# A change to a kernel

A Trainium2 kernel in raw Bass. Each change is traced through the code before it is run; then its result is given, and at the end why.

## The inputs

The reference program's inputs, by name, type and shape:

~~~text
L0_attn_X: float32 [2, 1024, 256]
L0_attn_ln_g: float32 [256]
L0_attn_ln_b: float32 [256]
L0_attn_Wq: float32 [256, 256]
L0_attn_bq: float32 [256]
L0_attn_Wk: float32 [256, 256]
L0_attn_bk: float32 [256]
L0_attn_Wv: float32 [256, 256]
L0_attn_bv: float32 [256]
L0_attn_Wo: float32 [256, 256]
L0_attn_bo: float32 [256]
L0_ffn_U: float32 [8, 256, 64]
L0_ffn_V: float32 [8, 64, 256]
L0_ffn_W1: float32 [256, 256]
L0_ffn_b1: float32 [256]
L0_ffn_W2: float32 [256, 8]
L0_ffn_b2: float32 [8]
~~~

## The kernel

This version passes the check below. Parts that the changes do not touch are left out, as marked.

~~~python
from contextlib import ExitStack
import concourse.bass as bass
from concourse import mybir
ALU = mybir.AluOpType
ACT = mybir.ActivationFunctionType
AX = mybir.AxisListType
F32 = mybir.dt.float32
BF16 = mybir.dt.bfloat16
I32 = mybir.dt.int32
P = 128
HEADS = 16
DH = 16
HPG = 4
VW = 32
CHUNK = 512
TPC = CHUNK // P
LN_EPS = 1e-5
MASKED = -1e30
RSQRT_MAGIC = float(0x5F3759DF)
DVE_RING, ACT_RING = 4, 3
STACKS = 4
PROBS = 3
TERMS, PARTS = 6, 3
ROWS = TERMS * DH
RES = 3
def max_units(tiles):
    units = []
    for t in range(tiles):
        for k0 in range(0, (t + 1) * P, CHUNK):
            w = min(CHUNK, (t + 1) * P - k0)
            n = 4 if w == P else 2 if w == 2 * P else 1
            units += [(t, k0, w, tuple(range(j, j + n)), k0 + w == (t + 1) * P) for j in range(0, HPG, n)]
    return units
def block_units(tiles, g, c):
    mine = [u for u, unit in enumerate(max_units(tiles)) if unit[0] // TPC == c]
    if g == c == 0:
        mine.sort(key=lambda u: max_units(tiles)[u][3][-1] >= HPG // 2)
    return mine
def score_steps(tiles):
    return [(c, kt, max(kt * P, c * CHUNK), kt == TPC * (c + 1) - 1)
            for c in range(tiles // TPC) for kt in range(TPC * (c + 1))]
# ... lines 42 to 67 left out
    def target(k):
        for (k0, n0), (k1, n1) in zip(course, course[1:]):
            if k < k1:
                return n0 + (n1 - n0) * (k - k0) / (k1 - k0)
        return len(todo)
# ... lines 73 to 95 left out
    for ev in order:
# ... lines 97 to 107 left out
def woven(*lists):
    at = sorted(((i + 0.5) / len(l), n, i) for n, l in enumerate(lists) for i in range(len(l)))
    return [lists[n][i] for _, n, i in at]
def program_order(batches, groups, tiles, parts):
    C = tiles // TPC
    ks, pairs = range(parts), range(0, tiles, 2)
    def chunk_tiles(c):
        return range(c * TPC, (c + 1) * TPC)
    def begin(b, c):
        return ([("xt", b, c, k) for k in ks] + [("qk", b, m, c, w) for m in ks for w in range(2)]
                + [("stack", b, 0, c)])
    def residual(b, c):
        return [("ot", b, c, k) for k in ks] + [
            ("r1", b, t) for t in pairs if t in chunk_tiles(c)] + [("ln2", b, c * TPC, TPC)]
    def mixture(b, c):
        return ([("x1t", b, c, k) for k in ks], [("h", b, c, k) for k in ks] + [("lg", b, c), ("weigh", b, c)])
    def maps(b, c):
        ts = chunk_tiles(c)
        o = [[("vx", b, t)] * (t in ts) + [("avt", b, t - 1)] * (t - 1 in ts) + [("u", b, t - 2)] * (t - 2 in ts)
             for t in range(ts[0], ts[-1] + 3)]
        return [e for part in o for e in part]
# ... lines 129 to 161 left out
        ot, (r4, r6, n) = res[1][:parts], res[1][parts:]
# ... lines 163 to 172 left out
def block_kernel(nc, x, vecs, rows, wq, wk, wv, wo, w1, w2, vt, ut, out):
    NB, S, D = x.shape
    T = S // P
    C = S // CHUNK
    KC = D // P
    E = w2.shape[1]
    ER = vt.shape[1]
    RC = ER // P
    G = HEADS // HPG
    units, steps = max_units(T), score_steps(T)
    U, ST = len(units), len(steps)
# ... lines 184 to 188 left out
    with ExitStack() as ctx:
        def sb(name, shape, dt=F32):
            return ctx.enter_context(nc.sbuf_tensor(name, shape, dt))
        def sem(name):
            return ctx.enter_context(nc.semaphore(name))
# ... lines 194 to 204 left out
        ident_b = sb("ident_b", [P, P], BF16)
# ... lines 206 to 215 left out
        mx = sb("mx", [P, 2, C, C, HPG, TPC])
        mres = sb("mres", [P, HPG, TPC])
        mhl = sb("mhl", [P, 2, PARTS, HPG, TPC], BF16)
        mrow = sb("mrow", [PARTS * HPG * TPC, 2, P], BF16)
# ... lines 220 to 227 left out
        lg = sb("lg", [P, C, TPC, E])
# ... lines 229 to 233 left out
        avx = sb("avx", [P, 2, ER])
        avt = sb("avt", [P, 2, ER])
        o_sb = y = x1
        early_x, early_xh = ([qk_raw[:, w, c, 0:TPC * D].rearrange("p (t d) -> p t d", d=D) for c in range(C)] for w in range(2))
        xt = pr[2][:].rearrange("p (c k) s -> p c k s", c=C)
        ps = ctx.enter_context(nc.psum_tensor("ps", [P, 8, CHUNK], F32))
        values_bank = ps[:, DVE_RING + ACT_RING, :]
        s_cols = sem("s_cols")
        s_flat = sem("s_flat")
        s_bv = sem("s_bv")
        s_w = {n: sem(f"s_w_{n}") for n in ("qk", "v", "o", "1", "2", "vt", "ut")}
        s_early = sem("s_early")
        s_x = [sem(f"s_x{i}") for i in range(T // 2)]
        s_ident = sem("s_ident")
        s_mask = sem("s_mask")
        s_one_minus = sem("s_one_minus")
        s_minus = sem("s_minus")
        s_ones = sem("s_ones")
        s_bo = sem("s_bo")
        s_dve = sem("s_dve")
        s_eps = sem("s_eps")
        s_variance = sem("s_variance")
        s_log = sem("s_log")
        s_root = sem("s_root")
        s_xh = sem("s_xh")
        s_act_full = sem("s_act_full")
        s_act_free = sem("s_act_free")
        s_dve_full = sem("s_dve_full")
        s_dve_free = sem("s_dve_free")
        s_high = sem("s_high")
        s_mid = sem("s_mid")
        s_low = sem("s_low")
        s_stack = [[[sem(f"s_stack{i}_{c}_{h}") for h in range(2)] for c in range(C)] for i in range(STACKS)]
        s_split = sem("s_split")
        s_rows = [sem(f"s_rows{i}") for i in range(2)]
        s_causal = sem("s_causal")
        s_value = sem("s_value")
        s_drain = sem("s_drain")
        s_x1 = sem("s_x1_done")
        s_logits = sem("s_logits")
        s_weighed = sem("s_weighed")
        s_y = sem("s_y")
        s_out = sem("s_out")
        def count(*kinds):
            return {ev: n + 1 for n, ev in enumerate(e for e in order if e[0] in kinds)}
        n_act = count("xt", "v", "score", "ot", "x1t", "h", "avt")
        n_dve = count("qk", "fold", "max", "rows", "turn", "r1", "lg", "vx", "u")
        n_high, n_part = count("qk"), count("part")
        n_weigh = count("weigh")
        n_variance = count("ln1", "r1", "u")
        n_root = {ev: n + 1 for n, ev in enumerate(quick)}
        def normalised(kind):
            done = [e for e in order if e[0] == kind]
            return {ev: sum(e[3] for e in done[:n + 1]) for n, ev in enumerate(done)}
        n_ln1, n_ln2, n_ln3 = normalised("ln1"), normalised("ln2"), normalised("ln3")
        n_logits = count("lg")
        n_split, n_rows = count("split"), count("rows")
        n_value, n_drain = count("value"), count("drain")
        on_diagonal = [s for s, (c, kt, q0, _) in enumerate(steps) if q0 == kt * P]
        n_causal = {ev: n + 1 for n, ev in enumerate(e for e in order if e[0] == "value" and e[3] in on_diagonal)}
        LOADS = 16 * 6
        first_unit, first_of_half = set(), {}
        for g in range(G):
            for c in range(C):
                mine = block_units(T, g, c)
                first_unit.add((g, mine[0]))
                for h in range(2):
                    u = next(u for u in mine if any(j // 2 == h for j in units[u][3]))
                    first_of_half.setdefault((g, u), []).append(h)
        def act_bank(ev):
            return ps[:, DVE_RING + (n_act[ev] - 1) % ACT_RING, :]
        def dve_bank(ev):
            return ps[:, (n_dve[ev] - 1) % DVE_RING, :]
        def probs(b, g, s):
            return pr[(n_value["value", b, g, s] - 1) % PROBS]
        def xh(b, c):
            return early_xh[c] if b else pr[0][:, 2 * c:2 * c + 2].rearrange("p h (t d) -> p (h t) d", d=D)
        def stored(b):
            return sum(ev[1] < b for ev in n_ln3)
        def part(w, c, n):
            return parts(w, c)[:, n]
        def parts(w, c):
            return qk_raw[:, w, c].bitcast(BF16).rearrange("p (n m s) -> p n m s", n=PARTS, m=KC)
        def stack_of(b, g):
            return (b * G + g) % STACKS
        def last_step(c):
            return [s for s in range(ST) if steps[s][0] == c][-1]
        def span(c):
            return slice(c * CHUNK, (c + 1) * CHUNK)
        def tile(t):
            return slice(t * P, (t + 1) * P)
        block = ctx.enter_context(nc.Block())
        @block.sync
        def _(sp):
            def weight(dst, src, name):
                sp.dma_start(dst, src.rearrange("(k p) n -> p k n", p=P)).then_inc(s_w[name], 16)
            for ev in order:
                kind, b = ev[:2]
                if kind == "load":
                    for i in range(T // 2):
                        if b and i == 0:
                            sp.wait_ge(s_x1, n_ln2["ln2", b - 1, (C - 1) * TPC, TPC])
                        sp.dma_start(x_in[:, 2 * i:2 * i + 2, :], x_v[b, :, 2 * i:2 * i + 2, :]).then_inc(s_x[i], 16)
                        if b == 0 and i == 1:
                            sp.dma_start(cols[:], vecs.rearrange("p (v k) -> p v k", v=5)).then_inc(s_cols, 16)
                            weight(w_qk[:, :, 0, :], wq, "qk")
                            weight(w_qk[:, :, 1, :], wk, "qk")
                    if b == 0:
                        sp.dma_start(flat[:], rows.partition_broadcast(P)).then_inc(s_flat, 16)
                        weight(w_v[:], wv, "v")
                        for k in range(KC):
                            sp.dma_start(bv[:, k:k + 1], rows[k * P:(k + 1) * P].rearrange("(p o) -> p o", o=1)).then_inc(s_bv, 16)
                if kind == "early":
                    for g in range(G):
                        for c in range(C):
                            for h in range(2):
                                sp.wait_ge(s_stack[g][c][h], LOADS * b)
                    for c in range(C):
                        sp.dma_start(early_x[c], x_v[b, :, c * TPC:(c + 1) * TPC, :]).then_inc(s_early, 16)
                if kind == "stack":
                    _, _, g, c = ev
                    n = b * G + g
                    if n >= STACKS:
                        sp.wait_ge(s_value, n_value["value", *divmod(n - STACKS, G), ST - 1])
                    q, k = stq[stack_of(b, g)], stk[stack_of(b, g)]
                    for i in range(2):
                        head = slice((2 * g + i) * DH, (2 * g + i + 1) * DH)
                        heads = slice(2 * i, 2 * i + 2)
                        q_parts = parts(0, c)[head].rearrange("p n m s -> p n (m s)")
                        k_parts = parts(1, c)[head].rearrange("p n m s -> p n (m s)")
                        made = ((s_high, n_high["qk", b, KC - 1, c, 1]), (s_mid, n_part["part", b, KC - 1, c, 1]),
                                (s_low, n_part["part", b, KC - 1, c, 1]))
                        for part_of_q, row, terms in ((0, 0, 3), (1, 3 * DH, 2), (2, 5 * DH, 1)):
                            sp.wait_ge(*made[part_of_q])
                            q_rows, k_row = slice(row, row + terms * DH), (5 * DH, 3 * DH, 0)[part_of_q]
                            k_rows = slice(k_row, k_row + (part_of_q + 1) * DH)
                            same = q_parts[:, part_of_q:part_of_q + 1].to_broadcast([DH, terms, KC * CHUNK])
                            sp.dma_start(q[q_rows, c, heads], same).then_inc(s_stack[stack_of(b, g)][c][i], 16)
                            sp.dma_start(k[k_rows, c, heads], k_parts[:, 0:part_of_q + 1]).then_inc(s_stack[stack_of(b, g)][c][i], 16)
                    if n == 0 and c == C - 1:
                        weight(w_o[:], wo, "o")
                        weight(w_1[:], w1, "1")
                        weight(w_2[:], w2, "2")
                        weight(v_t[:], vt, "vt")
                        weight(u_t[:], ut, "ut")
                if kind == "rows":
                    _, _, g, c = ev
                    if (b, g, c) != (0, 0, 0):
                        sp.wait_ge(s_dve_free, n_dve[ev])
                        sp.dma_start(stq[stack_of(b, g)][ROWS:ROWS + PARTS, c], mrow[:, c, :]).then_inc(s_rows[c], 16)
                if kind == "ln3":
                    _, _, t, n = ev
                    sp.wait_ge(s_y, n_ln3[ev])
                    sp.dma_start(out_v[b, :, t:t + n, :], y[:, t:t + n, :]).then_inc(s_out, 16)
            sp.wait_ge(s_out, 16 * stored(NB))
        @block.gpsimd
        def _(pool):
            pool.memset(minus[:], -1.0).then_inc(s_one_minus, 1)
            pool.memset(eps[:], LN_EPS).then_inc(s_eps, 1)
            pool.memset(ident[:], 0.0).then_inc(s_ident, 1)
            pool.wait_ge(s_ident, 1)
            pool.affine_select(out=ident[:], in_=ident[:], compare_op=ALU.not_equal, fill=1.0, base=0,
                               pattern=[[-1, P]], channel_multiplier=1).then_inc(s_ident, 1)
            pool.memset(ident_b[:], 0.0).then_inc(s_mask, 1)
            pool.memset(mask[:], 0.0).then_inc(s_mask, 1)
            pool.wait_ge(s_mask, 2)
            pool.affine_select(out=ident_b[:], in_=ident_b[:], compare_op=ALU.not_equal, fill=1.0, base=0,
                               pattern=[[-1, P]], channel_multiplier=1).then_inc(s_mask, 1)
            pool.affine_select(out=mask[:], in_=mask[:], compare_op=ALU.is_ge, fill=MASKED, base=0,
                               pattern=[[-1, P]], channel_multiplier=1).then_inc(s_mask, 1)
            pool.memset(va[:, :, :, DH:], 1.0).then_inc(s_ones, 1)
            for ev in order:
                kind, b = ev[:2]
                if kind == "bo":
                    pool.wait_ge(s_dve_free, n_dve["fold", 0])
                    pool.wait_ge(s_x[ev[2] // 2], 16 * (b + 1))
                    if b == 0 and ev[2] % TPC == 0:
                        pool.wait_ge(s_xh, ev[2] + TPC)
                    for t in range(ev[2], ev[2] + 2):
                        pool.tensor_tensor(x_in[:, t, :], x_in[:, t, :], flat[:, D:2 * D], ALU.add).then_inc(s_bo, 1)
                if kind == "part":
                    _, _, m, c, w = ev
                    pool.wait_ge(s_mid, n_part[ev])
                    pool.tensor_tensor(part(w, c, 2)[:, m], res[:, n_part[ev] % RES], part(w, c, 1)[:, m],
                                       ALU.subtract).then_inc(s_low, 1)
                if kind == "value" and ev in n_causal:
                    _, _, g, s = ev
                    q0 = steps[s][2]
                    blk = probs(b, g, s)[:, :, q0 % CHUNK:q0 % CHUNK + P]
                    pool.wait_ge(s_act_free, n_act["score", b, g, s, HPG - 1])
                    pool.affine_select(out=blk, in_=blk, compare_op=ALU.is_ge, fill=0.0, base=0,
                                       pattern=[[0, HPG], [1, P]], channel_multiplier=-1).then_inc(s_causal, 1)
        @block.scalar
        def _(act):
            nc.scalar.preload_act_table_set("natural_log_exp_and_others")
            act.wait_ge(s_one_minus, 1)
            def constant_rows(i):
                nc.scalar.activation(stk[i][ROWS:ROWS + PARTS].rearrange("p c h s -> p (c h s)").bitcast(F32),
                                     minus[ROWS:ROWS + PARTS, :].bitcast(F32).to_broadcast([PARTS, C * HPG * CHUNK // 2]),
                                     ACT.Copy).then_inc(s_minus, 1)
            constant_rows(0)
            for ev in order:
                kind, b = ev[:2]
                if ev in n_root:
                    first, second = root[:, n_root[ev] - 1, 0, :ev[3]], root[:, n_root[ev] - 1, 1, :ev[3]]
                    before = {"ln1": ev, "ln2": ("r1", b, ev[2] + ev[3] - 2), "ln3": ("u", b, ev[2] + ev[3] - 1)}[kind]
                    act.wait_ge(s_eps, 1)
                    act.wait_ge(s_variance, n_variance[before])
                    nc.scalar.activation(first, mv[:, ev[2]:ev[2] + ev[3], 1], ACT.Ln, bias=eps[:, 0:1]).then_inc(s_log, 1)
                    act.wait_ge(s_log, n_root[ev])
                    nc.scalar.activation(second, first, ACT.Exp, scale=-0.5).then_inc(s_root, 1)
                    if ev == quick[0]:
                        constant_rows(1)
                        act.wait_ge(s_cols, 16)
                if kind == "v" and b == 0 and ev[2] in (0, 2):
                    constant_rows(2 + ev[2] // 2)
                if kind in ("xt", "ot", "x1t", "h"):
                    _, _, c, k = ev
                    act.wait_ge(s_act_full, n_act[ev])
                    if kind == "xt":
                        ins = nc.scalar.activation(xt[:, c, k, :], act_bank(ev), ACT.Identity,
                                                   scale=cols[:, 0, k:k + 1], bias=cols[:, 1, k:k + 1])
                    elif kind == "h":
                        ins = nc.scalar.activation(h_t[:, k, :], act_bank(ev), ACT.Relu, bias=cols[:, 4, k:k + 1])
                    else:
                        ins = nc.scalar.activation((o_t if kind == "ot" else x1_t)[:, k, :], act_bank(ev), ACT.Copy)
                    ins.then_inc(s_act_free, 1)
                if ev == ("rows", 0, 0, 0):
                    act.wait_ge(s_dve_free, n_dve[ev])
                    act.dma_start(stq[0][ROWS:ROWS + PARTS, 0], mrow[:, 0, :]).then_inc(s_rows[0], 16)
                if kind == "v":
                    t = ev[2]
                    act.wait_ge(s_act_full, n_act[ev])
                    nc.scalar.activation(va[:, t:t + 2, :, 0:DH], act_bank(ev).rearrange("p (t h d) -> p t h d", t=2, h=HEADS),
                                         ACT.Copy).then_inc(s_act_free, 1)
                if kind == "qk":
                    _, _, m, c, w = ev
                    act.wait_ge(s_dve_full, n_dve[ev])
                    nc.scalar.activation(part(w, c, 0)[:, m], dve_bank(ev),
                                         ACT.Identity, bias=cols[:, 2 + w, m:m + 1]).then_inc(s_high, 1)
                if kind == "part":
                    _, _, m, c, w = ev
                    act.wait_ge(s_dve_free, n_dve["qk", b, m, c, w])
                    nc.scalar.activation(part(w, c, 1)[:, m], res[:, n_part[ev] % RES], ACT.Copy).then_inc(s_mid, 1)
                if kind == "score":
                    _, _, g, s, j = ev
                    c, kt, q0, _ = steps[s]
                    n = n_value["value", b, g, s]
                    if j == 0 and n > PROBS:
                        act.wait_ge(s_value, n - PROBS)
                    act.wait_ge(s_act_full, n_act[ev])
                    nc.scalar.activation(probs(b, g, s)[:, j, q0 - c * CHUNK:], act_bank(ev)[:, q0 - c * CHUNK:],
                                         ACT.Exp, scale=DH ** -0.5).then_inc(s_act_free, 1)
                if kind == "drain":
                    _, _, g, c = ev
                    act.wait_ge(s_value, n_value["value", b, g, last_step(c)])
                    n = n_drain[ev]
                    if n > 2:
                        before = [e for e in order if e[0] == "drain"][n - 3]
                        act.wait_ge(s_dve_full, n_dve["turn", *before[1:]])
                    nc.scalar.activation(av_raw[:, n % 2, :], values_bank, ACT.Copy).then_inc(s_drain, 1)
                if kind == "weigh":
                    c = ev[2]
                    act.wait_ge(s_logits, n_logits["lg", b, c])
                    nc.scalar.activation(le[:, c], lg[:, c], ACT.Exp).then_inc(s_weighed, 1)
                if kind == "avt":
                    t = ev[2]
                    act.wait_ge(s_act_full, n_act[ev])
                    if t >= 2:
                        act.wait_ge(s_dve_full, n_dve["u", b, t - 2])
                    nc.scalar.activation(avt[:, t % 2, :], act_bank(ev), ACT.Copy).then_inc(s_act_free, 1)
        @block.vector
        def _(dve):
            done = [0]
            def link(ins):
                done[0] += 1
                ins.then_inc(s_dve, 1)
                dve.wait_ge(s_dve, done[0])
            def refine_rstd(ts, ev):
                first = root[:, n_root[ev] - 1, 1, :len(ts)]
                v, t, i = (nv[:, n, :len(ts)] for n in range(3))
                span_ = slice(ts[0], ts[-1] + 1)
                link(nc.vector.tensor_scalar(v, mv[:, span_, 1], LN_EPS, None, ALU.add))
                dve.wait_ge(s_root, n_root[ev])
                link(nc.vector.tensor_tensor(t, first, first, ALU.mult))
                link(nc.vector.scalar_tensor_tensor(i, t, -0.5, v, ALU.mult, ALU.mult))
                link(nc.vector.scalar_tensor_tensor(rstd[:, span_], i, 1.5, first, ALU.add, ALU.mult))
            def make_rstd(ts):
                v, i, yy, t = (nv[:, n, :len(ts)] for n in range(4))
                span_ = slice(ts[0], ts[-1] + 1)
                link(nc.vector.tensor_scalar(v, mv[:, span_, 1], LN_EPS, None, ALU.add))
                link(nc.vector.tensor_scalar(i.bitcast(I32), v.bitcast(I32), 1, None, ALU.logical_shift_right))
                link(nc.vector.tensor_scalar(yy.bitcast(I32), i.bitcast(I32), -1.0, RSQRT_MAGIC, ALU.mult, ALU.add))
                for step in range(3):
                    link(nc.vector.tensor_tensor(t, yy, yy, ALU.mult))
                    link(nc.vector.scalar_tensor_tensor(i, t, -0.5, v, ALU.mult, ALU.mult))
                    dst = rstd[:, span_] if step == 2 else yy
                    link(nc.vector.scalar_tensor_tensor(dst, i, 1.5, yy, ALU.add, ALU.mult))
            def statistics(ts, src, ev):
                for t in ts:
                    if kind == "ln1" and b == 0 and t % 2 == 0:
                        dve.wait_ge(s_x[t // 2], 16)
                    ins = nc.vector.bn_stats(st6[:, t, :], src[:, t - ts[0], :])
                link(ins)
                for t in ts:
                    ins = nc.vector.bn_aggr(mv[:, t, :], st6[:, t, :])
                ins.then_inc(s_variance, 1)
                dve.wait_ge(s_variance, n_variance[ev])
            def normalise(ts, dst, src, sem_, ev):
                if ev in n_root:
                    refine_rstd(ts, ev)
                else:
                    make_rstd(ts)
                for t in ts:
                    nc.vector.tensor_scalar(dst[:, t - ts[0], :], src[:, t - ts[0], :], mv[:, t, 0:1], rstd[:, t:t + 1],
                                            ALU.subtract, ALU.mult).then_inc(sem_, 1)
            for ev in order:
                kind, b = ev[:2]
                if kind == "ln1":
                    _, _, t, n = ev
                    if b:
                        dve.wait_ge(s_early, 16 * C * b)
                    c = t // TPC
                    src = early_x[c] if b else x_in[:, t:t + n]
                    statistics(range(t, t + n), src, ev)
                    normalise(range(t, t + n), xh(b, c), src, s_xh, ev)
                if kind == "qk":
                    _, _, m, c, w = ev
                    if n_high[ev] == 1:
                        dve.wait_ge(s_cols, 16)
                        dve.wait_ge(s_flat, 16)
                    dve.wait_ge(s_high, n_high[ev])
                    if n_high[ev] > RES:
                        dve.wait_ge(s_low, n_high[ev] - RES)
                    nc.vector.scalar_tensor_tensor(
                        res[:, n_high[ev] % RES], dve_bank(ev), cols[:, 2 + w, m:m + 1],
                        part(w, c, 0)[:, m], ALU.add, ALU.subtract).then_inc(s_dve_free, 1)
                if kind == "fold":
                    dve.wait_ge(s_flat, 16)
                    dve.wait_ge(s_dve_full, n_dve[ev])
                    nc.vector.tensor_tensor(flat[:, D:2 * D], dve_bank(ev)[:, 0:D], flat[:, D:2 * D], ALU.add).then_inc(s_dve_free, 1)
                if kind == "max":
                    _, _, g, u = ev
                    t, k0, w, heads, _ = units[u]
                    dve.wait_ge(s_dve_full, n_dve[ev])
                    if (g, u) in first_unit and b * G + g >= 2:
                        dve.wait_ge(s_split, n_split["split", *divmod(b * G + g - 2, G), t // TPC])
                    dst = mx[:, g % 2, t // TPC, k0 // CHUNK, heads[0]:heads[-1] + 1, t % TPC]
                    src = dve_bank(ev)[:, 0:len(heads) * w].rearrange("p (h k) -> p h k", k=w)
                    nc.vector.tensor_reduce(dst, src, AX.X, ALU.max).then_inc(s_dve_free, 1)
                    last_max = n_dve[ev]
                if kind == "split":
                    _, _, g, c = ev
                    dve.wait_ge(s_dve_free, last_max)
                    whole = mx[:, g % 2, c, 0]
                    if c:
                        link(nc.vector.tensor_tensor(whole, mx[:, g % 2, c, 0], mx[:, g % 2, c, 1], ALU.max))
                    if b * G + g:
                        dve.wait_ge(s_dve_full, n_dve["rows", *divmod(b * G + g - 1, G), c])
                    link(nc.vector.tensor_copy(mhl[:, c, 0], whole))
                    link(nc.vector.tensor_tensor(mres[:], whole, mhl[:, c, 0], ALU.subtract))
                    link(nc.vector.tensor_copy(mhl[:, c, 1], mres[:]))
                    nc.vector.tensor_tensor(mhl[:, c, 2], mres[:], mhl[:, c, 1], ALU.subtract).then_inc(s_split, 1)
                if kind == "rows":
                    _, _, g, c = ev
                    dve.wait_ge(s_dve_full, n_dve[ev])
                    if b * G + g:
                        dve.wait_ge(s_rows[c], 16 * (b * G + g))
                    nc.vector.tensor_copy(mrow[:, c, :], dve_bank(ev)[0:PARTS * HPG * TPC, 0:P]).then_inc(s_dve_free, 1)
                if kind == "turn":
                    _, _, g, c = ev
                    dve.wait_ge(s_dve_full, n_dve[ev])
                    if b and g == 0 and c == 0:
                        dve.wait_ge(s_out, 16 * stored(b))
                    o4 = dve_bank(ev).rearrange("p (t h v) -> p t h v", t=TPC, h=HPG)
                    link(nc.vector.reciprocal(rs[:], o4[:, :, :, DH]))
                    nc.vector.tensor_tensor(
                        o_sb[:, c * TPC:(c + 1) * TPC, g * HPG * DH:(g + 1) * HPG * DH].rearrange(
                            "p t (h d) -> p t h d", h=HPG),
                        o4[:, :, :, 0:DH], rs[:].unsqueeze(3).to_broadcast([P, TPC, HPG, DH]),
                        ALU.mult).then_inc(s_dve_free, 1)
                if kind == "r1":
                    t = ev[2]
                    dve.wait_ge(s_dve_full, n_dve[ev])
                    dve.wait_ge(s_bo, b * T + t + 2)
                    nc.vector.tensor_tensor(x_in[:, t:t + 2, :], dve_bank(ev).rearrange("p (t d) -> p t d", t=2),
                                            x_in[:, t:t + 2, :], ALU.add).then_inc(s_dve_free, 1)
                    dve.wait_ge(s_dve_free, n_dve[ev])
                    statistics((t, t + 1), x_in[:, t:t + 2], ev)
                if kind == "ln2":
                    normalise(range(ev[2], ev[2] + ev[3]), x1[:, ev[2]:ev[2] + ev[3]], x_in[:, ev[2]:ev[2] + ev[3]], s_x1, ev)
                if kind == "lg":
                    c = ev[2]
                    dve.wait_ge(s_dve_full, n_dve[ev])
                    b2 = flat[:, 2 * D:].unsqueeze(1).to_broadcast([P, TPC, E])
                    nc.vector.tensor_tensor(lg[:, c], dve_bank(ev)[:, 0:TPC * E].rearrange("p (t e) -> p t e", t=TPC), b2,
                                            ALU.add).then_inc(s_dve_free, 1)
                    dve.wait_ge(s_dve_free, n_dve[ev])
                    link(nc.vector.tensor_reduce(sm[:, c], lg[:, c], AX.X, ALU.max))
                    nc.vector.tensor_tensor(lg[:, c], lg[:, c], sm[:, c].unsqueeze(2).to_broadcast([P, TPC, E]),
                                            ALU.subtract).then_inc(s_logits, 1)
                if kind == "alpha":
                    c = ev[2]
                    dve.wait_ge(s_weighed, n_weigh["weigh", b, c])
                    link(nc.vector.tensor_reduce(sm[:, c], le[:, c], AX.X, ALU.add))
                    link(nc.vector.reciprocal(sm[:, c], sm[:, c]))
                    link(nc.vector.tensor_tensor(alpha[:, c], le[:, c], sm[:, c].unsqueeze(2).to_broadcast([P, TPC, E]),
                                                 ALU.mult))
                if kind == "vx":
                    t = ev[2]
                    dve.wait_ge(s_dve_full, n_dve[ev])
                    if t >= 2:
                        dve.wait_ge(s_act_full, n_act["avt", b, t - 2])
                    nc.vector.tensor_tensor(
                        avx[:, t % 2, :].rearrange("p (e r) -> p e r", e=E),
                        dve_bank(ev).rearrange("p (e r) -> p e r", e=E),
                        alpha[:, t // TPC, t % TPC, :].unsqueeze(2).to_broadcast([P, E, ER // E]),
                        ALU.mult).then_inc(s_dve_free, 1)
                if kind == "u":
                    t = ev[2]
                    dve.wait_ge(s_dve_full, n_dve[ev])
                    nc.vector.tensor_tensor(x1[:, t, :], dve_bank(ev)[:, 0:D], x1[:, t, :], ALU.add).then_inc(s_dve_free, 1)
                    dve.wait_ge(s_dve_free, n_dve[ev])
                    statistics((t,), x1[:, t:t + 1], ev)
                if kind == "ln3":
                    normalise(range(ev[2], ev[2] + ev[3]), y[:, ev[2]:ev[2] + ev[3]], x1[:, ev[2]:ev[2] + ev[3]], s_y, ev)
        @block.tensor
        def _(pe):
            def take_act(ev):
                if n_act[ev] > ACT_RING:
                    pe.wait_ge(s_act_free, n_act[ev] - ACT_RING)
                return act_bank(ev)
            def take_dve(ev):
                if n_dve[ev] > DVE_RING:
                    pe.wait_ge(s_dve_free, n_dve[ev] - DVE_RING)
                return dve_bank(ev)
            def weights(name, b, n=16):
                if b == 0:
                    pe.wait_ge(s_w[name], n)
            def turn(bank, src, k, sem_=None, done=0):
                for i in range(TPC):
                    if sem_ is not None:
                        pe.wait_ge(sem_, done - TPC + 1 + i)
                    last = nc.tensor.transpose(bank[:, tile(i)], src[:, i, tile(k)], ident[:])
                return last
            def product(out_, lhs, rhs, n, copied=None):
                for k in range(n):
                    if copied:
                        pe.wait_ge(s_act_free, n_act[copied(k)])
                    last = nc.tensor.matmul(out_, lhs(k), rhs(k), start=(k == 0), stop=(k == n - 1))
                return last
            def turn_over(bank, n):
                for _ in range(n):
                    nc.tensor.matmul(bank, ident_b[:], ident_b[:].unsqueeze(1).to_broadcast([P, TPC, P]),
                                     start=True, stop=True)
# ... lines 689 to 691 left out
            for ev in order:
                kind, b = ev[:2]
                if kind in ("xt", "ot", "x1t"):
# ... lines 695 to 700 left out
                    if kind == "ot":
                        pe.wait_ge(s_dve_free, n_dve["turn", b, G - 1, c])
                        src = o_sb[:, c * TPC:(c + 1) * TPC]
                    if kind == "x1t":
                        by_tile = s_x1, n_ln2["ln2", b, c * TPC, TPC]
                        src = x1[:, c * TPC:(c + 1) * TPC]
                    turn(bank, src, k, *(by_tile if k == 0 else ())).then_inc(s_act_full, 1)
                    if ev == ("xt", 0, 0, KC - 1):
                        turn_over(values_bank, 5)
                if kind == "qk":
                    _, _, m, c, w = ev
                    bank = take_dve(ev)
                    weights("qk", b, 32)
                    product(bank, lambda k: w_qk[:, k, w, tile(m)], lambda k: xt[:, c, k, :], KC,
                            lambda k: ("xt", b, c, k)).then_inc(s_dve_full, 1)
                if kind == "fold":
                    bank = take_dve(ev)
                    weights("o", b)
                    pe.wait_ge(s_bv, 16 * KC)
                    product(bank[:, 0:D], lambda k: bv[:, k:k + 1].to_broadcast([P, P]), lambda k: w_o[:, k, :], KC).then_inc(s_dve_full, 1)
                if kind == "v":
                    t = ev[2]
                    bank = take_act(ev)
                    weights("v", b)
                    for i in range(2):
                        c, n = divmod(t + i, TPC)
                        last = product(bank[:, i * D:(i + 1) * D], lambda k: xt[:, c, k, tile(n)], lambda k: w_v[:, k, :], KC)
                    last.then_inc(s_act_full, 1)
                if kind == "max":
                    _, _, g, u = ev
                    t, k0, w, heads, diagonal = units[u]
                    q, k = stq[stack_of(b, g)], stk[stack_of(b, g)]
                    for h in first_of_half.get((g, u), []):
                        pe.wait_ge(s_stack[stack_of(b, g)][t // TPC][h], LOADS * ((b * G + g) // STACKS + 1))
                    if b == 0 and g == 0:
                        pe.wait_ge(s_mask, 4)
                    bank = take_dve(ev)
                    for i, j in enumerate(heads):
                        last = nc.tensor.matmul(bank[:, i * w:(i + 1) * w], q[0:ROWS, t // TPC, j, tile(t % TPC)],
                                                k[0:ROWS, k0 // CHUNK, j, 0:w], start=True, stop=not diagonal)
                        if diagonal:
                            last = nc.tensor.matmul(bank[:, (i + 1) * w - P:(i + 1) * w], ident_b[:], mask[:],
                                                    start=False, stop=True)
                    last.then_inc(s_dve_full, 1)
                if kind == "rows":
                    _, _, g, c = ev
                    pe.wait_ge(s_split, n_split["split", b, g, c])
                    nc.tensor.matmul(take_dve(ev)[0:PARTS * HPG * TPC, 0:P], mhl[:, c].rearrange("p a h t -> p (a h t)"),
                                     ident_b[:], start=True, stop=True).then_inc(s_dve_full, 1)
                if kind == "score":
                    _, _, g, s, j = ev
                    c, kt, q0, _ = steps[s]
                    bank = take_act(ev)
                    if kt == 0 and j == 0:
                        if c and g < 2:
                            turn_over(bank, 6 if g else 13)
                        if b == c == 0:
                            pe.wait_ge(s_minus, g + 1)
                        pe.wait_ge(s_rows[c], 16 * (b * G + g + 1))
                    nc.tensor.matmul(bank[:, q0 - c * CHUNK:], stk[stack_of(b, g)][0:ROWS + PARTS, kt // TPC, j, tile(kt % TPC)],
                                     stq[stack_of(b, g)][0:ROWS + PARTS, c, j, q0 - c * CHUNK:],
                                     start=True, stop=True).then_inc(s_act_full, 1)
                if kind == "value":
                    _, _, g, s = ev
                    c, kt, q0, ends = steps[s]
                    if ev in n_causal:
                        pe.wait_ge(s_causal, n_causal[ev])
                    else:
                        pe.wait_ge(s_act_free, n_act["score", b, g, s, HPG - 1])
                    if n_value[ev] == 1:
                        pe.wait_ge(s_ones, 1)
                    if g == 0:
                        pe.wait_ge(s_act_free, n_act["v", b, kt // 2 * 2])
                    if kt == 0:
                        if n_drain["drain", b, g, c] > 1:
                            pe.wait_ge(s_drain, n_drain["drain", b, g, c] - 1)
                    for j in range(HPG):
                        last = nc.tensor.matmul(values_bank[j * VW:(j + 1) * VW, q0 - c * CHUNK:],
                                                va[:, kt, g * HPG + j, :], probs(b, g, s)[:, j, q0 - c * CHUNK:],
                                                start=(kt == 0), stop=ends)
                    last.then_inc(s_value, 1)
                if kind == "turn":
                    _, _, g, c = ev
                    n = n_drain["drain", b, g, c]
                    pe.wait_ge(s_drain, n)
                    bank = take_dve(ev)
                    for i in range(TPC):
                        last = nc.tensor.transpose(bank[:, tile(i)], av_raw[:, n % 2, tile(i)], ident[:])
                    last.then_inc(s_dve_full, 1)
                if kind == "r1":
                    t = ev[2]
                    bank = take_dve(ev)
                    weights("o", b)
                    for i in range(2):
                        last = product(bank[:, i * D:(i + 1) * D], lambda k: o_t[:, k, tile((t + i) % TPC)], lambda k: w_o[:, k, :], KC,
                                       lambda k: ("ot", b, t // TPC, k))
                    last.then_inc(s_dve_full, 1)
                if kind == "h":
                    _, _, c, m = ev
                    bank = take_act(ev)
                    weights("1", b)
                    product(bank, lambda k: w_1[:, k, tile(m)], lambda k: x1_t[:, k, :], KC,
                            lambda k: ("x1t", b, c, k)).then_inc(s_act_full, 1)
                if kind == "lg":
                    c = ev[2]
                    bank = take_dve(ev)
                    weights("2", b)
                    pe.wait_ge(s_act_free, n_act["h", b, c, KC - 1])
                    for i in range(TPC):
                        last = product(bank[:, i * E:(i + 1) * E], lambda k: h_t[:, k, tile(i)],
                                       lambda k: w_2[:, k, :], KC)
                    last.then_inc(s_dve_full, 1)
                if kind == "vx":
                    t = ev[2]
                    bank = take_dve(ev)
                    weights("vt", b)
                    product(bank, lambda k: x1_t[:, k, tile(t % TPC)], lambda k: v_t[:, k, :], KC).then_inc(s_dve_full, 1)
                if kind == "avt":
                    t = ev[2]
                    bank = take_act(ev)
                    pe.wait_ge(s_dve_free, n_dve["vx", b, t])
                    for r in range(RC):
                        last = nc.tensor.transpose(bank[:, tile(r)], avx[:, t % 2, tile(r)], ident[:])
                    last.then_inc(s_act_full, 1)
                if kind == "u":
                    t = ev[2]
                    bank = take_dve(ev)
                    weights("ut", b)
                    pe.wait_ge(s_act_free, n_act["avt", b, t])
                    product(bank[:, 0:D], lambda k: avt[:, t % 2, tile(k)], lambda k: u_t[:, k, :], RC).then_inc(s_dve_full, 1)
def kernel(**inputs):
    import numpy as np
# ... lines 833 to 836 left out
    D = x.shape[-1]
    n = D // P
    def by_pairs(v):
        return v.reshape(-1, HEADS // HPG, 2, n, DH).transpose(0, 3, 1, 2, 4).reshape(v.shape)
    def by_partition(v):
        return v.reshape(n, P).T
    vecs = np.concatenate([by_partition(v) for v in (
        a["L0_attn_ln_g"], a["L0_attn_ln_b"], by_pairs(a["L0_attn_bq"]), by_pairs(a["L0_attn_bk"]), a["L0_ffn_b1"])], axis=1)
    rows = np.concatenate([a["L0_attn_bv"], a["L0_attn_bo"], a["L0_ffn_b2"]])
    ins = {
        "x": x, "vecs": vecs, "rows": rows,
        "wq": by_pairs(a["L0_attn_Wq"]), "wk": by_pairs(a["L0_attn_Wk"]), "wv": a["L0_attn_Wv"], "wo": a["L0_attn_Wo"],
        "w1": a["L0_ffn_W1"], "w2": a["L0_ffn_W2"],
        "vt": a["L0_ffn_V"].transpose(2, 0, 1).reshape(D, -1),
        "ut": a["L0_ffn_U"].transpose(0, 2, 1).reshape(-1, D),
# ... lines 852 to 854 left out
    for name, v in ins.items():
        v = np.ascontiguousarray(v)
        arrays[f"in_{name}"] = v
        args.append(nc.dram_tensor(f"in_{name}", v.shape, mybir.dt.from_np(v.dtype), kind="ExternalInput").ap())
    out = nc.dram_tensor("out_y", x.shape, mybir.dt.from_np(x.dtype), kind="ExternalOutput").ap()
# ... lines 860 to 863 left out
~~~

## The check

Each version is built for the chip and then run in the instruction-level simulator with its race detector on. The run must end, and the outputs must be finite and agree with the reference within bounds. A version can fail by a data race, a semaphore race, a deadlock, NaN or inf, wrong values, a read of memory that it has not written, or a refusal by the build. The simulator fills memory that was never written with NaN and refuses most reads of bytes that still belong to an earlier tile.

## Change 1, to the kernel above

~~~diff
--- before.py
+++ after.py
@@ -265,6 +265,8 @@
         s_low = sem("s_low")
         s_stack = [[[sem(f"s_stack{i}_{c}_{h}") for h in range(2)] for c in range(C)] for i in range(STACKS)]
         s_split = sem("s_split")
+        s_whole = sem("s_whole")
+        s_pool = sem("s_pool")
         s_rows = [sem(f"s_rows{i}") for i in range(2)]
         s_causal = sem("s_causal")
         s_value = sem("s_value")
@@ -276,8 +278,8 @@
         s_out = sem("s_out")
         def count(*kinds):
             return {ev: n + 1 for n, ev in enumerate(e for e in order if e[0] in kinds)}
-        n_act = count("xt", "v", "score", "ot", "x1t", "h", "avt")
-        n_dve = count("qk", "fold", "max", "rows", "turn", "r1", "lg", "vx", "u")
+        n_act = count("xt", "v", "score", "rows", "ot", "x1t", "h", "avt")
+        n_dve = count("qk", "fold", "max", "turn", "r1", "lg", "vx", "u")
         n_high, n_part = count("qk"), count("part")
         n_weigh = count("weigh")
         n_variance = count("ln1", "r1", "u")
@@ -379,7 +381,7 @@
                 if kind == "rows":
                     _, _, g, c = ev
                     if (b, g, c) != (0, 0, 0):
-                        sp.wait_ge(s_dve_free, n_dve[ev])
+                        sp.wait_ge(s_act_free, n_act[ev])
                         sp.dma_start(stq[stack_of(b, g)][ROWS:ROWS + PARTS, c], mrow[:, c, :]).then_inc(s_rows[c], 16)
                 if kind == "ln3":
                     _, _, t, n = ev
@@ -402,8 +404,29 @@
             pool.affine_select(out=mask[:], in_=mask[:], compare_op=ALU.is_ge, fill=MASKED, base=0,
                                pattern=[[-1, P]], channel_multiplier=1).then_inc(s_mask, 1)
             pool.memset(va[:, :, :, DH:], 1.0).then_inc(s_ones, 1)
+            done = 0
+            def link(ins):
+                nonlocal done
+                done += 1
+                ins.then_inc(s_pool, 1)
+                pool.wait_ge(s_pool, done)
             for ev in order:
                 kind, b = ev[:2]
+                if kind == "max":
+                    last_max = n_dve[ev]
+                if kind == "split":
+                    _, _, g, c = ev
+                    whole = mx[:, g % 2, c, 0]
+                    if c:
+                        pool.wait_ge(s_whole, b * G + g + 1)
+                    else:
+                        pool.wait_ge(s_dve_free, last_max)
+                    if b * G + g:
+                        pool.wait_ge(s_act_full, n_act["rows", *divmod(b * G + g - 1, G), c])
+                    link(pool.tensor_copy(mhl[:, c, 0], whole))
+                    link(pool.tensor_tensor(mres[:], whole, mhl[:, c, 0], ALU.subtract))
+                    link(pool.tensor_copy(mhl[:, c, 1], mres[:]))
+                    pool.tensor_tensor(mhl[:, c, 2], mres[:], mhl[:, c, 1], ALU.subtract).then_inc(s_split, 1)
                 if kind == "bo":
                     pool.wait_ge(s_dve_free, n_dve["fold", 0])
                     pool.wait_ge(s_x[ev[2] // 2], 16 * (b + 1))
@@ -458,8 +481,14 @@
                     else:
                         ins = nc.scalar.activation((o_t if kind == "ot" else x1_t)[:, k, :], act_bank(ev), ACT.Copy)
                     ins.then_inc(s_act_free, 1)
+                if kind == "rows":
+                    _, _, g, c = ev
+                    act.wait_ge(s_act_full, n_act[ev])
+                    if b * G + g:
+                        act.wait_ge(s_rows[c], 16 * (b * G + g))
+                    nc.scalar.activation(mrow[:, c, :], act_bank(ev)[0:PARTS * HPG * TPC, 0:P], ACT.Copy).then_inc(s_act_free, 1)
                 if ev == ("rows", 0, 0, 0):
-                    act.wait_ge(s_dve_free, n_dve[ev])
+                    act.wait_ge(s_act_free, n_act[ev])
                     act.dma_start(stq[0][ROWS:ROWS + PARTS, 0], mrow[:, 0, :]).then_inc(s_rows[0], 16)
                 if kind == "v":
                     t = ev[2]
@@ -582,24 +611,10 @@
                     src = dve_bank(ev)[:, 0:len(heads) * w].rearrange("p (h k) -> p h k", k=w)
                     nc.vector.tensor_reduce(dst, src, AX.X, ALU.max).then_inc(s_dve_free, 1)
                     last_max = n_dve[ev]
-                if kind == "split":
+                if kind == "split" and ev[3]:
                     _, _, g, c = ev
                     dve.wait_ge(s_dve_free, last_max)
-                    whole = mx[:, g % 2, c, 0]
-                    if c:
-                        link(nc.vector.tensor_tensor(whole, mx[:, g % 2, c, 0], mx[:, g % 2, c, 1], ALU.max))
-                    if b * G + g:
-                        dve.wait_ge(s_dve_full, n_dve["rows", *divmod(b * G + g - 1, G), c])
-                    link(nc.vector.tensor_copy(mhl[:, c, 0], whole))
-                    link(nc.vector.tensor_tensor(mres[:], whole, mhl[:, c, 0], ALU.subtract))
-                    link(nc.vector.tensor_copy(mhl[:, c, 1], mres[:]))
-                    nc.vector.tensor_tensor(mhl[:, c, 2], mres[:], mhl[:, c, 1], ALU.subtract).then_inc(s_split, 1)
-                if kind == "rows":
-                    _, _, g, c = ev
-                    dve.wait_ge(s_dve_full, n_dve[ev])
-                    if b * G + g:
-                        dve.wait_ge(s_rows[c], 16 * (b * G + g))
-                    nc.vector.tensor_copy(mrow[:, c, :], dve_bank(ev)[0:PARTS * HPG * TPC, 0:P]).then_inc(s_dve_free, 1)
+                    nc.vector.tensor_tensor(mx[:, g % 2, c, 0], mx[:, g % 2, c, 0], mx[:, g % 2, c, 1], ALU.max).then_inc(s_whole, 1)
                 if kind == "turn":
                     _, _, g, c = ev
                     dve.wait_ge(s_dve_full, n_dve[ev])
@@ -745,8 +760,8 @@
                 if kind == "rows":
                     _, _, g, c = ev
                     pe.wait_ge(s_split, n_split["split", b, g, c])
-                    nc.tensor.matmul(take_dve(ev)[0:PARTS * HPG * TPC, 0:P], mhl[:, c].rearrange("p a h t -> p (a h t)"),
-                                     ident_b[:], start=True, stop=True).then_inc(s_dve_full, 1)
+                    nc.tensor.matmul(take_act(ev)[0:PARTS * HPG * TPC, 0:P], mhl[:, c].rearrange("p a h t -> p (a h t)"),
+                                     ident_b[:], start=True, stop=True).then_inc(s_act_full, 1)
                 if kind == "score":
                     _, _, g, s, j = ev
                     c, kt, q0, _ = steps[s]
~~~

### Trace

1. The diff, hunk by hunk.
- Two new semaphores: `s_whole`, `s_pool`.
- `n_act` gains "rows"; `n_dve` loses it. Both PSUM rings renumber (ACT banks 4 to 6, DVE banks 0 to 3).
- sync "rows": the wait moves to `s_act_free`, `n_act`; the DMA from `mrow` is unchanged.
- gpsimd: a `link` helper, `last_max`, and a "split" block on `mx`, `mhl`, `mres`.
- scalar: a "rows" copy from `act_bank` into `mrow`; the wait of the first DMA moves to `s_act_free`.
- vector: "split" keeps only the combine for c = 1, now on `s_whole`; "rows" is gone.
- tensor: "rows" uses `take_act` and `s_act_full`.

2. Counters. Does each `n_act` event increment both ACT semaphores exactly once? The PE's rows matmul ends in `.then_inc(s_act_full, 1)`, and the scalar copy ends in `.then_inc(s_act_free, 1)`. Both loops walk `order`, so the k-th increment belongs to the k-th event. The DVE ring loses an event on both sides, since PE no longer increments `s_dve_full` there and vector no longer increments `s_dve_free`. As an example, if rows has n_act = 20, it takes bank 4 + 19 % 3 = 5, PE waits `s_act_free` ≥ 17, scalar waits `s_act_full` ≥ 20, and event 23 waits for the 20th free. Reuse of the bank is ordered.

3. Stale lookups. A surviving `n_dve["rows", ...]` would be a KeyError. The old users were sync rows, the scalar first DMA, vector split and vector rows. All four are rewritten or removed. `count` uses the kind only. The omitted tensor lines at 695 to 700 belong to xt/ot/x1t and cannot be inspected.

4. Pool split, first trip (b, g, c) = (0, 0, 0). `last_max` is set by the same pass over `order` as vector's, so it names the same last max event. `pool.wait_ge(s_dve_free, last_max)` follows every `tensor_reduce` into `mx[:, 0, 0, 0]`. No rows wait is needed because b * G + g = 0. The three linked instructions wait for `s_pool` 1, 2, 3. The fourth increments `s_split` to 1, which is what PE waits for. `mhl` is written in all three parts before `mhl[:, c]` is read: part 0 and part 1 finished before the fourth issues, and part 2 is the one signalled.

5. Split for c = 1. Vector waits `s_dve_free` ≥ `last_max`, combines `mx[..., 1, 0]` with `mx[..., 1, 1]`, and increments `s_whole`. One such event exists per (b, g) with C = 2, so event (0, 0) gives 1, (0, 3) gives 4, and (1, 0) gives 5, against `b * G + g + 1` = 1, 4, 5. The last of batch b is b * 4 + 4. The combine is no longer linked on vector; does a later vector instruction touch the same bytes unordered? The next writer of slot g % 2 is the first max unit of group g + 2, which waits `s_split` for group g in that c. That count comes from pool after `s_whole`, so it includes the combine and pool's linked reads of `whole`. Ordered.

6. `mhl` reuse. Pool overwrites `mhl[:, c]` after `s_act_full` ≥ n_act of the previous group's rows, whose increment sits on the very matmul that reads `mhl`. For (1, 0, c), `divmod(3, 4)` gives (0, 3), the right group. Closed.

7. `mres` reuse. The fourth instruction of split c = 0 reads `mres` with no own-engine wait; split c = 1 writes `mres` later. Could cores cross? The Trainium skill's GPSIMD page warns that consecutive Pool instructions do not synchronise different cores, yet core k serves only its own 16 partitions and takes its share in sequence. `mres` is read and written on the same partitions, but that alone is no wait between the old read and the write. The linked copy that stands between them gives the wait. True read-after-write pairs (`mhl` 0, `mres`, `mhl` 1) each have a `link` wait. No hazard appears.

8. Operand legality. Pool may not touch PSUM, per the skill's PSUM page. `mx`, `mhl`, `mres` all come from `sb(...)`. Shapes: `whole` is [128, 4, 4], `mhl[:, c, 0]` is [128, 4, 4], `mres` likewise. The mixed fp32/bf16 subtract has the form of the kernel's "part" instruction. Scalar reads PSUM [48, 128] fp32 and writes `mrow` [48, 128] bf16 in SBUF; ScalarE reads PSUM of any dtype. The values are one bf16 part times an identity, so the copy back to bf16 is exact.

9. `mrow` and `s_rows`. Scalar waits `s_rows[c]` ≥ 16 * (b * G + g) before overwriting: 0 for the first, 16 for (0, 1), 64 for (1, 0). Each group adds 16, and only one DMA per c is in flight, since the next waits for `s_act_free` of the copy that itself waited for the previous DMA. For (0, 0, 0) the copy block stands before the DMA block in scalar's body, and `act.wait_ge(s_act_free, n_act[ev])` orders the DMA's read after its completion. The score wait of 16 * (b * G + g + 1) still matches.

10. Deadlock. New waits of each event: pool split on an earlier max, on vector at the same event, on earlier rows, and on its own linked instructions; PE rows on the same split (before it) and on ACT three ring places back; scalar rows on PE at the same event and on an earlier DMA; sync rows, and scalar's first DMA, on the scalar copy at the same event. All point backwards in `order`. Pool now also stands in the path to rows: "part" waits ACT at its own event, causal "value" waits earlier scores, and "bo" waits for "fold". If "bo" preceded a split while "fold" followed it, the PE would stall; the placement is in the omitted `program_order`, and the printed lines do not show such a placement. Likewise, a value lag at exactly three steps could be tightened by the extra ring place; `attention_order` is omitted. Neither is evidenced.

11. Orderings lost with the removed vector waits. Vector's rows wait on `s_rows` served only `mrow`, which vector no longer writes. The rows DMA into a reused `stq` stack is still behind sync's "stack" wait on `s_value` of group n - 4, in sync's own order. Vector's other readers of PSUM carry their own `s_dve_full` wait, or for "qk" `s_high`, which scalar raises after `s_dve_full`. Nothing depended on the removed ones.

12. Python scoping: `done = 0` is local to the gpsimd function and `nonlocal done` binds to it; `n_split`, `mx`, `D` are visible from the closure. Closed.

13. Weighing. No race, count mismatch or illegal operand is found. The riskiest new access is pool's read and rewrite of `mx`/`mhl`, closed by `pool.wait_ge(s_whole, b * G + g + 1)` and `pool.wait_ge(s_act_full, n_act["rows", ...])`. The remaining risk is a stall through the hidden order, from pool's "bo" or the fuller ACT ring. The forecast is a pass.

Verdict before the run: it passes the check (chance of passing: 84 in 100).

### Result

The version passed the check. It also gave the right result on a Trainium2 chip.

## Why change 1 passed

A near version deadlocked:

~~~text
DeadlockException: Deadlock detected!
simulate(): machine quiescent with 62 timeline(s) still parked — deadlock:
  core 0 I-161: parked on SemWait { wait: SyncWait { sync_type: semaphore, id: 128, ant_name: Some("s_act_free"), wait_mode: sem_ge_imm, wait_value: Some(42), wait_reg: None }, receive_overhead_ns: 0 }
  core 0 I-2169: parked on SemWait { wait: SyncWait { sync_type: semaphore, id: 129, ant_name: Some("s_dve_full"), wait_mode: sem_ge_imm, wait_value: Some(60), wait_reg: None }, receive_overhead_ns: 7 }
[cut]
~~~

From that version to this one:

~~~diff
--- before.py
+++ after.py
@@ -611,4 +611,9 @@
                     src = dve_bank(ev)[:, 0:len(heads) * w].rearrange("p (h k) -> p h k", k=w)
                     nc.vector.tensor_reduce(dst, src, AX.X, ALU.max).then_inc(s_dve_free, 1)
+                    last_max = n_dve[ev]
+                if kind == "split" and ev[3]:
+                    _, _, g, c = ev
+                    dve.wait_ge(s_dve_free, last_max)
+                    nc.vector.tensor_tensor(mx[:, g % 2, c, 0], mx[:, g % 2, c, 0], mx[:, g % 2, c, 1], ALU.max).then_inc(s_whole, 1)
                 if kind == "turn":
                     _, _, g, c = ev
~~~

The easiest place to break is the combine for `c` = 1. Pool now reads `mx[:, g % 2, c, 0]` only after `pool.wait_ge(s_whole, b * G + g + 1)`, and the sole source of that count is vector's `tensor_tensor(..., ALU.max).then_inc(s_whole, 1)` under `if kind == "split" and ev[3]:`. There is one such event per group, so (0, 0) gives 1 and (1, 0) gives 5, equal to the waits. Before it, `dve.wait_ge(s_dve_free, last_max)` makes the maxima complete. This rule comes from the code.

The near version lacks those vector lines, so `s_whole` stays 0. Pool's first split with `c` = 1 waits for 1 for ever and `s_split` gets no increment for it. Pool's causal `affine_select` behind that split never runs, so the PE "value" event that needs it stops at `pe.wait_ge(s_causal, ...)`, and everything behind PE and pool starves. The message shows waits for `s_act_free` at 42 and `s_dve_full` at 60. These are likely downstream waiters: the shown part names neither `s_whole` nor pool's wait, and the rest is cut.

The other moved accesses hold too. The repeated `mhl` write waits on `s_act_full` of the matmul that read it, and scalar waits on `s_rows[c]` before it rewrites `mrow`.

The trace in hindsight. The forecast was right. Step 5 decided it: it found the one vector increment of `s_whole` per group and matched 1, 4, 5 to pool's waits. Steps 6 and 9 closed the reuse of `mhl` and `mrow`. No conclusion is false, but the list of old users in step 3 is incomplete: PE's "rows" matmul also looked up `n_dve` through `take_dve(ev)`, and the diff moves it to `take_act(ev)`. Step 10 rested partly on the left-out `program_order` and `attention_order`; the pass settles its two doubts, a "bo" placed ahead of "fold" and a stall from the fuller ACT ring, for this order. Step 3 left the omitted tensor lines open, and the build and run settle that as well. The correct chip result is evidence for this version only.

To carry over. When part of a sequence moves to another engine and a new semaphore joins the halves, find the instruction left on the old engine that increments it, and compare its count per event with each wait, because a missing increment stalls the consumer and all that follows.
